# A change to a kernel

A Trainium2 kernel in raw Bass. Each change is traced through the code before it is run; then its result is given, and at the end why.

## The inputs

From the reference program:

~~~python
kernel_name = 'mk_cond_resid_d4_seqx_r8_0f6c89'
~~~

The reference program's inputs, by name, type and shape:

~~~text
x: float32 [16, 128, 256]
cond_2048: float32 [16, 256]
L0_cond_Wq: float32 [128, 128]
L0_cond_Wk: float32 [128, 128]
L0_cond_Wv: float32 [128, 128]
L0_cond_b: float32 [1]
L1_cond_W_ih: float32 [256, 768]
L1_cond_W_hh: float32 [256, 768]
L1_cond_b_ih: float32 [768]
L1_cond_b_hh: float32 [768]
L2_cond_coupling: float32 [256, 256]
L2_cond_bias: float32 [256]
L3_cond_W_emb: float32 [256, 512]
L3_cond_b_emb: float32 [512]
L3_cond_g_norm: float32 [256]
L3_cond_W_qkv: float32 [256, 768]
L3_cond_g_q: float32 [16]
L3_cond_g_k: float32 [16]
L3_cond_W_out: float32 [256, 256]
~~~

## The kernel

This version passes the check below. Parts that the changes do not touch are left out, as marked.

~~~python
import numpy as np
import concourse.bass as bass
import concourse.mybir as mybir
from contextlib import ExitStack
FP32 = mybir.dt.float32
BF16 = mybir.dt.bfloat16
FP16 = mybir.dt.float16
ALU = mybir.AluOpType
ACT = mybir.ActivationFunctionType
AXIS_X = mybir.AxisListType.X
B = 16
T = 128
N = 256
KC = N // 128
SLOT = KC * B
HEADS = 16
D0 = T // HEADS
V0 = 2 * D0 + 1
D3 = N // HEADS
V3 = D3 + 1
GROUPS = 4
NEG = 60000.0
EPS = 1e-6
CLAMP = 20.0
S0_BANK = [(0, 1, 5)[h % 3] for h in range(HEADS - 1)] + [1]
S0_DISTANCE = [4, 2, 4] + [3] * (HEADS - 4) + [2]
S3_BANK = (4, 5, 3, 4)
L0_DRAIN = 6
P_SHIFT = 0.7 / 0.8
def rk4_coefficients():
    dt, eps, beta = 0.01, 0.08, 0.8
    a = [dt / 2, dt / 2, dt, dt / 6]
    def unit(i):
        return [1.0 if j == i else 0.0 for j in range(5)]
    p_stage = [unit(0)]
    for s in range(3):
        c = a[s] * eps
        p_stage.append([unit(0)[i] + c * (unit(s + 1)[i] - beta * p_stage[s][i]) for i in range(5)])
    p_next = unit(0)
    for s, w in enumerate((1, 2, 2, 1)):
        p_next = [p_next[i] + dt * eps / 6 * w * (unit(s + 1)[i] - beta * p_stage[s][i]) for i in range(5)]
    rows = []
    for s in range(4):
        if s < 3:
            own = unit(1)
        else:
            own = [(-unit(1)[i] + unit(2)[i] + 2 * unit(3)[i] + unit(4)[i]) / 3 for i in range(5)]
        rows.append([own[i] - a[s] * p_stage[s][i] + a[s] * unit(s + 1)[i] for i in range(5)])
    return a, rows, p_next
def cond_resid_kernel(nc, x_cbn, x_seq, cond_rows, cond_t, wq_pad, wk_pad, wv_t, b0, w_ih, w_hh, b_ih, b_hh, b_hn,
                      coupling_t, bias_t, w_emb, b_emb, g_norm, w_qkv, g_q, g_k, w_out, identity_in, row_consts_in, select_in, out):
    ctx = ExitStack()
    with ctx:
        def sb(name, shape, dtype=FP32):
            return ctx.enter_context(nc.sbuf_tensor(name, shape, dtype))
        def sem(name):
            return ctx.enter_context(nc.semaphore(name))
        bank = [ctx.enter_context(nc.psum_tensor(f"bank{i}", [128, 512], FP32)) for i in range(8)]
        SEQ = sb("SEQ", [128, (T + 1) * SLOT])
        GI = sb("GI", [128, T * 96])
        seq = SEQ[:].rearrange("p (s k b) -> p s k b", k=KC, b=B)
        gi4 = GI[:].rearrange("p (t j b) -> p t j b", j=6, b=B)
        x_b0 = sb("x_b0", [128, N])
        identity = sb("identity", [128, 128])
        row_consts = sb("row_consts", [128, 9])
        wq_sb = sb("wq_sb", [128, GROUPS, 128]); wk_sb = sb("wk_sb", [128, GROUPS, 128]); wv_sb = sb("wv_sb", [128, T])
# ... lines 67 to 71 left out
        WHH = sb("WHH", [128, 3, KC, 3 * N], BF16); WC = sb("WC", [128, 3, KC, N], BF16)
# ... lines 73 to 79 left out
        k_full = sb("k_full", [128, 2 * N]); k_hi_part = sb("k_hi_part", [128, 2 * N], FP16)
        q_stack = sb("q_stack", [128, 2, GROUPS, N], FP16); k_stack = sb("k_stack", [128, 2, GROUPS, N], FP16)
        v_parts = sb("v_parts", [128, 2, KC, HEADS, V0], FP16)
        negmax0 = sb("negmax0", [128, 4, KC]); rsum0 = sb("rsum0", [128, KC, HEADS])
        probs0 = sb("probs0", [128, 4, KC, N]); probs0_t = sb("probs0_t", [128, 4, 2, KC, N], FP16)
        y_sum = sb("y_sum", [128, KC, HEADS, D0]); y_sb = sb("y_sb", [128, KC, T])
        q_tile = sb("q_tile", [128, 4, 32]); q_clip = sb("q_clip", [128, 32])
# ... lines 87 to 103 left out
        negmax3 = sb("negmax3", [128, 4, 4]); rsum3 = sb("rsum3", [128, HEADS])
        probs3 = probs0[:].rearrange("p a c (j t) -> p a (c j) t", t=T)
        probs3_t = probs0_t[:, 0:2].rearrange("p a w c (j t) -> p a w (c j) t", t=T)
        o_sb = sb("o_sb", [128, N]); o_t = sb("o_t", [128, KC, T]); out_sb = sb("out_sb", [128, N])
        a2_ready = sem("a2_ready")
# ... lines 109 to 153 left out
        p0_ready = sem("p0_ready")
# ... lines 155 to 157 left out
        p_hi_ready = sem("p_hi_ready")
        p_lo_ready = sem("p_lo_ready")
# ... lines 160 to 164 left out
        pv0_ready = sem("pv0_ready")
# ... lines 166 to 170 left out
        q_stacked = sem("q_stacked")
# ... lines 172 to 192 left out
        s0_ready = sem("s0_ready")
# ... lines 194 to 200 left out
        t0_ready = sem("t0_ready")
# ... lines 202 to 227 left out
        a, Rc, Pc = rk4_coefficients()
        def at_least(engine, semaphore, value):
            if not isinstance(value, int) or value > 0:
                engine.wait_ge(semaphore, value)
        def head_before(b, h, back):
            return (b, h - back) if h >= back else (b - 1, h - back + HEADS)
        def l3_batches(engine_type, body):
            body(0)
            with nc.Fori(0, B - 2, engines=(engine_type,)) as u:
                body(u + 1)
            body(B - 1)
        def has_next(b):
            return not (isinstance(b, int) and b == B - 1)
        def l0_slots(engine_type, slot):
            for h in range(HEADS):
                slot(0, 0, h)
            with nc.Fori(0, B // 2 - 1, engines=(engine_type,)) as u:
                for half in range(2):
                    for h in range(HEADS):
                        slot(u * 2 + half + 1, 1 - half, h)
            for h in range(HEADS + L0_DRAIN):
                slot(B - 1, 1, h)
        def C(s):
            return bank[s % 2][:, 0:32]
        Grz = bank[2][:, 0:128].rearrange("p (j w b) -> p j w b", j=4, w=2)
        Gn = bank[3][:, 0:32]
        def QP(s):
            return bank[4 + s % 2][:, 0:32]
        th_ps = bank[6][:, 0:64].rearrange("p (s n) -> p s n", s=2)
        with nc.Block() as block:
            @block.sync
            def _(sp):
# ... lines 260 to 263 left out
                sp.dma_start(wv_sb[:], wv_t).then_inc(first_loaded, 16)
                sp.dma_start(identity[:], identity_in).then_inc(first_loaded, 16)
                sp.dma_start(select_sb[:], select_in).then_inc(first_loaded, 16)
                sp.dma_start(x_b0[:], x_cbn[:, 0]).then_inc(x_loaded, 16)
# ... lines 268 to 284 left out
                    sp.dma_start(out[:, bass.ds(b, 1), :], out_sb[:].unsqueeze(1)).then_inc(out_stored, 16)
                sp.wait_ge(out_stored, 16 * B)
            @block.tensor
            def _(pe):
                mm = nc.tensor.matmul
                pe.wait_ge(first_loaded, 112)
                pe.wait_ge(ones_ready, 1)
                def l0_project(b, pair, w_sb, ready, i):
                    if i == 0 and w_sb is wq_sb:
                        at_least(pe, k_copied, b * 2 + pair)
                        if pair == 0:
                            at_least(pe, v_lo_ready, b)
                            pe.wait_ge(x_loaded, (b + 1) * 16)
                    if i == 0 and w_sb is wk_sb:
                        pe.wait_ge(q_copied, b * 2 + pair + 1)
                    product = mm(bank[4][:, i * N:(i + 1) * N], w_sb[:, 2 * pair + i], x_b0[:], start=(i == 0), stop=True, skip_group_check=True)
                    if i == 1:
                        product.then_inc(ready, 1)
                def l0_project_v(b):
                    pe.wait_ge(k_copied, b * 2 + 2)
                    for kc in range(KC):
                        i = mm(bank[4][:, kc * T:kc * T + T], x_b0[:, kc * 128:kc * 128 + 128], wv_sb[:], start=(kc == 0), stop=True, skip_group_check=True)
                    i.then_inc(v0_ready, 1)
                def l0_pe_slot(b, parity, h):
                    n = b * HEADS + h
                    if h < HEADS:
                        if h % 8 == 0:
                            pe.wait_ge(q_stacked, b * 2 + h // 8 + 1)
                            pe.wait_ge(k_stacked, b * 2 + h // 8 + 1)
                        at_least(pe, p0_ready, n + 1 - S0_DISTANCE[h])
                        rows = slice(32 * (h % 4), 32 * (h % 4) + 32)
                        for qc in range(KC):
                            i = mm(bank[S0_BANK[h]][:, qc * N:(qc + 1) * N], q_stack[rows, parity, h // 4, qc * 128:(qc + 1) * 128], k_stack[rows, parity, h // 4], start=(qc == 0), stop=True, skip_group_check=True)
                        i.then_inc(s0_ready, 1)
                    if h == 0:
                        l0_project_v(b)
                    if not isinstance(n, int) or 3 <= n < B * HEADS + 3:
                        pe.wait_ge(p0_ready, n - 2)
                        at_least(pe, p_lo_ready, n - 4)
                        for kc in range(KC):
                            for qc in range(KC):
                                i = nc.tensor.transpose(bank[2 + (h - 3) % 2][:, kc * N + qc * 128:kc * N + qc * 128 + 128], probs0[:, (h - 3) % 4, qc, kc * 128:kc * 128 + 128], identity[:])
                        i.then_inc(t0_ready, 1)
                    if not isinstance(n, int) or 5 <= n < B * HEADS + 5:
                        hv = (h - 5) % HEADS
                        vp = parity if h >= 5 else 1 - parity
                        bv = b if h >= 5 else b - 1
                        pe.wait_ge(p_lo_ready, n - 4)
                        if hv == 0:
                            pe.wait_ge(v_lo_ready, bv + 1)
                            at_least(pe, y0_taken, bv)
                        for qc in range(KC):
                            for kc in range(KC):
                                for part in range(2):
                                    first, last = kc == 0 and part == 0, kc == KC - 1 and part == 1
                                    i = mm(bank[6 + qc][:, hv * V0:(hv + 1) * V0], probs0_t[:, (h - 5) % 4, part, kc, qc * 128:qc * 128 + 128],
                                           v_parts[:, vp, kc, hv], start=(hv == 0 and first), stop=last, skip_group_check=True)
                        i.then_inc(pv0_ready, 1)
                    if not (isinstance(b, int) and b == B - 1):
                        for pair in range(2):
                            if h in (4 + 6 * pair, 5 + 6 * pair):
                                l0_project(b + 1, pair, wq_sb, qr0_ready, h % 2)
                            if h in (7 + 6 * pair, 8 + 6 * pair):
                                l0_project(b + 1, pair, wk_sb, kr0_ready, 1 - h % 2)
                for pair in range(2):
                    for i in range(2):
                        l0_project(0, pair, wq_sb, qr0_ready, i)
                    for i in range(2):
                        l0_project(0, pair, wk_sb, kr0_ready, i)
                l0_slots(mybir.EngineType.PE, l0_pe_slot)
                pe.wait_ge(weights_loaded, 15 * 16)
                pe.wait_ge(y0_added, B)
                for j in range(4):
                    for k in range(KC):
                        i = mm(bank[6][:, j * B:(j + 1) * B], w_emb_sb[:, k, j * 128:(j + 1) * 128], condT[:, k * B:(k + 1) * B], start=(j == 0 and k == 0), stop=(k == KC - 1), skip_group_check=True)
                i.then_inc(emb_ready, 1)
                pe.wait_ge(y0_added, B)
                with nc.Fori(0, 4, engines=(mybir.EngineType.PE,)) as c:
                    for j in range(6):
                        pe.wait_ge(gi_a if j % 2 == 0 else gi_d, c * 3)
                        for k in range(KC):
                            i = mm(bank[j][:].rearrange("p (t b) -> p t b", b=B), w_ih_sb[:, k, j * 128:(j + 1) * 128], seq[:, bass.ds(c * 32 + 1, 32), k, :], start=(k == 0), stop=(k == KC - 1), skip_group_check=True)
                        i.then_inc(gi_ready, 1)
                pe.wait_ge(splits_ready, 1)
                pe.wait_ge(gi_a, 12)
                pe.wait_ge(gi_d, 12)
                def coupling(t,s,parts,src,first,last):
                    i=0; n=len(parts)*4
                    for w in parts:
                        for m in range(2):
                            for k in range(2):
                                mm=nc.tensor.matmul(bank[s%2][:,m*16:m*16+16],WC[:,w,k,m*128:m*128+128],src[:,s%2,k*16:k*16+16],
                                    start=(first and i==0),stop=(last and i==n-1),skip_group_check=True)
                                i+=1
                    return mm
                def gru_products(dst,chunks,j0):
                    i=0
                    for j in chunks:
                        for w in range(3):
                            for k in range(2):
                                mm=nc.tensor.matmul(dst[:,j-j0],WHH[:,w,k,j*128:j*128+128],h_split[:,k],start=(i==0),stop=(i==len(chunks)*6-1),skip_group_check=True)
                                i+=1
                    return mm
                def gru(tau):
                    pe.wait_ge(hs_ready,tau+1)
                    gru_products(Grz,range(4),0).then_inc(grz_ready,1)
                def gru_n(tau):
                    for j in range(2):
                        dst=Gn[:,j*16:j*16+16]
                        nc.tensor.matmul(dst,bhn3[:,j*128:j*128+128],ones16[:],start=(j==0),stop=False,skip_group_check=True)
                        for w,half in ((0,0),(1,0),(2,0),(0,1),(1,1)):
                            for k in range(2):
                                mm=nc.tensor.matmul(dst,WHH[:,w,k,(4+j)*128:(5+j)*128],h_split[:,k,half],start=False,stop=(j==1 and k==1 and w==1 and half==1),skip_group_check=True)
                    mm.then_inc(gn_ready,1)
                def step(t,g):
                    for s in range(4):
                        pe.wait_ge(th_ready,t*4+s+1)
                        coupling(t,s,(0,1,2),th_hi,True,False)
                        pe.wait_ge(tl_ready,t*4+s+1)
                        coupling(t,s,(0,1),th_lo,False,True).then_inc(c_ready,1)
                        if g and s==0: gru(t+2)
                        if g and s==1: gru_n(t+2)
                pe.wait_ge(bias3,16)
                for tau in range(2):
                    gru(tau); gru_n(tau)
                for t in range(2): step(t,True)
                with nc.Fori(1,(T-2)//2,engines=(mybir.EngineType.PE,)) as t:
                    for uu in range(2): step(t*2+uu,True)
                step(T-2,False); step(T-1,False)
                pe.wait_ge(qc_ready, T + 1)
                for g in range(T // 8):
                    if g % 4 == 0:
                        pe.wait_ge(sq3_ready, g // 4 + 1)
                    for k in range(KC):
                        i = mm(bank[0][:, g:g + 1], sq3[:, k, 8 * g:8 * g + 8].rearrange("p t b -> p (t b)"), mean_ones[:, 0:1], start=(g == 0 and k == 0), stop=(k == KC - 1), skip_group_check=True)
                i.then_inc(ms3_ready, 1)
                pe.wait_ge(rs3_ready, 1)
                nc.tensor.transpose(bank[1][0:T // 8, 0:128], rstd3[:], identity[:]).then_inc(rst3_ready, 1)
                pe.wait_ge(rs_rows_ready, 1)
                for g in range(T // 8):
                    i = mm(bank[2 + g // 4][:, (g % 4) * 128:(g % 4) * 128 + 128], select_sb[:, g], rstd_rows[:], start=(g % 4 == 0), stop=True, skip_group_check=True)
                    if g % 4 == 3:
                        i.then_inc(rsb3_ready, 1)
                pe.wait_ge(xg_ready, 1)
                def l3_project(b):
                    pe.wait_ge(xn_ready, b + 1)
                    at_least(pe, v3_copied, b)
                    for k in range(KC):
                        mm(bank[1][:], xn[:, k], w_qkv_sb[:, k, 0:2 * N], start=(k == 0), stop=(k == KC - 1), skip_group_check=True)
                    for k in range(KC):
                        i = mm(bank[0][:, 0:N], xn[:, k], w_qkv_sb[:, k, 2 * N:], start=(k == 0), stop=(k == KC - 1), skip_group_check=True)
                    i.then_inc(qkv3_ready, 1)
                def l3_head_rows(b):
                    pe.wait_ge(qk3_ready, b + 1)
                    at_least(pe, q3_copied, b)
                    at_least(pe, k3_copied, b)
                    for w in range(2):
                        for g in range(GROUPS):
                            i = nc.tensor.transpose(bank[2 + w][:, g * T:(g + 1) * T], qk_pad[:, w, 4 * g:4 * g + 4].rearrange("p h d -> p (h d)"), identity[:])
                        i.then_inc(qkt3_ready, 1)
                def l3_scores(b, g):
                    at_least(pe, p3_ready, b * GROUPS + (1 if g == 3 else 0))
                    rows = slice(32 * g, 32 * g + 32)
                    for j in range(4):
                        for part in range(2):
                            i = mm(bank[S3_BANK[g]][:, j * T:(j + 1) * T], q3_stack[rows, j], k3_parts[rows, part, j], start=(j == 0 and part == 0), stop=(part == 1), skip_group_check=True)
                    i.then_inc(s3_ready, 1)
                def l3_transposes(b, g):
                    pe.wait_ge(p3_ready, b * GROUPS + g + 1)
                    at_least(pe, p3_lo_ready, b * GROUPS + g - 1)
                    if g == 0:
                        at_least(pe, out_ready, b)
                    for j in range(4):
                        i = nc.tensor.transpose(bank[(6, 2)[g % 2]][:, j * T:(j + 1) * T], probs3[:, g, j], identity[:])
                    i.then_inc(t3_ready, 1)
                def l3_values(b, g):
                    pe.wait_ge(p3_lo_ready, b * GROUPS + g + 1)
                    if g == 0:
                        pe.wait_ge(v3_copied, b + 1)
                        at_least(pe, o3_ready, b)
                    for j in range(4):
                        h = 4 * j + g
                        for part in range(2):
                            for w in range(2):
                                i = mm(bank[7][:, h * V3:(h + 1) * V3], probs3_t[:, g % 2, part, j], v3_parts[:, w, h], start=(h == 0 and part == 0 and w == 0), stop=(part == 1 and w == 1), skip_group_check=True)
                    i.then_inc(pv3_ready, 1)
                def l3_pe_body(b):
# ... lines 472 to 492 left out
                    for k in range(KC):
                        i = nc.tensor.transpose(bank[0][:, k * 128:(k + 1) * 128], o_sb[:, k * 128:(k + 1) * 128], identity[:])
                    i.then_inc(ot3_ready, 1)
                    pe.wait_ge(x3_taken, b + 1)
                    for k in range(KC):
                        mm(bank[6][:, k * 128:(k + 1) * 128], x3_b[:, k], identity[:], start=(k == 0), stop=False, skip_group_check=True)
                    pe.wait_ge(ot3_copied, b + 1)
                    for k in range(KC):
                        i = mm(bank[6][:, 0:N], o_t[:, k], w_out_sb[:, k], start=False, stop=(k == KC - 1), skip_group_check=True)
                    i.then_inc(final_ready, 1)
                l3_project(0)
                l3_head_rows(0)
                l3_batches(mybir.EngineType.PE, l3_pe_body)
            @block.scalar
            def _(act):
                def l0_prepare_q(b, pair):
                    pe_count = b * 2 + pair
                    act.wait_ge(qr0_ready, pe_count + 1)
                    at_least(act, q_stacked, pe_count)
                    nc.scalar.activation(q_full[:], bank[4][:], ACT.Identity, scale=1.0 / float(np.sqrt(D0)), bias=row_consts[:, 0:1])
                    nc.scalar.activation(q_hi_part[:], bank[4][:], ACT.Identity, scale=row_consts[:, 1:2], bias=row_consts[:, 2:3]).then_inc(q_copied, 1)
                def l0_prepare_k(b, pair):
                    act.wait_ge(k_copied, b * 2 + pair + 1)
                    at_least(act, k_stacked, b * 2 + pair)
                    nc.scalar.activation(k_hi_part[:], k_full[:], ACT.Copy, scale=row_consts[:, 3:4]).then_inc(k_hi_ready, 1)
                def l0_prepare_v(b, parity):
                    act.wait_ge(v0_ready, b + 1)
                    at_least(act, pv0_ready, (b - 1) * HEADS)
                    for kc in range(KC):
                        i = nc.scalar.activation(v_parts[:, parity, kc, :, 0:D0], bank[4][:, kc * T:(kc + 1) * T].rearrange("p (h d) -> p h d", d=D0), ACT.Copy)
                    i.then_inc(v_hi_ready, 1)
                def l0_act_slot(b, parity, h):
                    n = b * HEADS + h
                    if h < HEADS:
                        act.wait_ge(m0_ready, n + 1)
                        at_least(act, t0_ready, n - 3)
                        for qc in range(KC):
                            i = nc.scalar.activation(probs0[:, h % 4, qc], bank[S0_BANK[h]][:, qc * N:(qc + 1) * N], ACT.Exp, bias=negmax0[:, h % 4, qc:qc + 1])
                        i.then_inc(p0_ready, 1)
                    if h == 0:
                        l0_prepare_v(b, parity)
                    if not isinstance(n, int) or 3 <= n < B * HEADS + 3:
                        act.wait_ge(t0_ready, n - 2)
                        at_least(act, pv0_ready, n - 6)
                        nc.scalar.activation(probs0_t[:, (h - 3) % 4, 0].rearrange("p c k -> p (c k)"), bank[2 + (h - 3) % 2][:], ACT.Copy).then_inc(p_hi_ready, 1)
                    if not (isinstance(b, int) and b == B - 1):
                        if h in (5, 11):
                            l0_prepare_q(b + 1, h // 11)
                        if h in (9, 15):
                            l0_prepare_k(b + 1, h // 15)
                act.wait_ge(first_loaded, 112)
                for pair in range(2):
                    l0_prepare_q(0, pair)
                    l0_prepare_k(0, pair)
                l0_slots(mybir.EngineType.Activation, l0_act_slot)
                act.wait_ge(gate_bias_ready, 1)
                with nc.Fori(0, 4, engines=(mybir.EngineType.Activation,)) as c:
                    for j in (0, 2, 4):
                        act.wait_ge(gi_ready, c * 6 + j + 1)
                        nc.scalar.activation(gi4[:, bass.ds(c * 32, 32), j, :], bank[j][:].rearrange("p (t b) -> p t b", b=B), ACT.Identity, bias=gate_bias[:, j:j + 1]).then_inc(gi_a, 1)
                A=nc.scalar.activation
                def gates(tau):
                    act.wait_ge(a2_ready,tau+1)
                    A(trz[:],gsum[:,1],ACT.Tanh,scale=0.5).then_inc(trz_ready,1)
                def omzs(tau):
                    act.wait_ge(trz_ready,tau+1)
                    A(omz[:],trz[:,32:64],ACT.Copy,scale=-0.5,bias=0.5).then_inc(omz_ready,1)
                def cand(tau):
                    act.wait_ge(npre_ready,tau+1)
                    A(ncand[:],npre[:],ACT.Tanh).then_inc(n_ready,1)
                def hhi(tau):
                    act.wait_ge(h_ready,tau+2)
                    A(h_split[:,:,0,:],h_tile[:],ACT.Copy).then_inc(hh_ready,1)
                def drives(t):
                    act.wait_ge(drive_ready,t+1)
                    for i,c in enumerate((a[0],a[2],a[3])):
                        x=A(dscaled[:,i],drive[:],ACT.Copy,scale=c)
                    x.then_inc(dsc_ready,1)
                def step(t,g,prep):
                    for s in range(4):
                        act.wait_ge(q_ready,t*4+s+1)
                        A(th_hi[:,s%2],QP(s),ACT.Tanh).then_inc(th_ready,1)
                        A(th_ps[:,s%2],QP(s),ACT.Tanh).then_inc(t_ready,1)
                        if s==0:
                            if g: hhi(t+1)
                            act.wait_ge(qc_ready,t+1)
                            qv=q_clip[:]
                        else: qv=QP(s)
                        A(qsq[:,s%2],qv,ACT.Square).then_inc(sq_done,1)
                        if s==0:
                            act.wait_ge(p_ready,t+1)
                            A(kp[:,1],p_tile[:],ACT.Copy,scale=Rc[1][0]).then_inc(kp_ready,1)
                            A(kp[:,2],p_tile[:],ACT.Copy,scale=Rc[2][0])
                            A(kp[:,3],p_tile[:],ACT.Copy,scale=Rc[3][0]).then_inc(kp_ready,1)
                            A(kp[:,4],p_tile[:],ACT.Copy,scale=Pc[0])
                        if s==3 and g: cand(t+2)
                        A(pterm[:,s],qv,ACT.Copy,scale=Pc[s+1]).then_inc(pterm_ready,1)
                        if s==2 and g:
                            gates(t+2)
                            omzs(t+2)
                        if s==3 and prep: drives(t+1)
                act.wait_ge(init,1)
                for tau in range(2):
# ... lines 596 to 598 left out
                with nc.Fori(1,(T-2)//2,engines=(mybir.EngineType.Activation,)) as t:
                    for uu in range(2): step(t*2+uu,True,True)
                step(T-2,False,True); step(T-1,False,False)
                act.wait_ge(rst3_ready, 1)
                nc.scalar.activation(rstd_rows[:], bank[1][0:T // 8, 0:128], ACT.Copy).then_inc(rs_rows_ready, 1)
                def l3_norm(b):
                    act.wait_ge(xg_ready, 1)
                    at_least(act, qkv3_ready, b)
                    for k in range(KC):
                        i = nc.scalar.activation(xn[:, k], xg[:, :, k, bass.ds(b, 1)].rearrange("p t o -> p (t o)"), ACT.Identity, scale=gain_shift[:, k, bass.ds(b, 1)], bias=gain_shift[:, 2 + k, bass.ds(b, 1)])
                    i.then_inc(xn_ready, 1)
                def l3_squares(b):
                    act.wait_ge(qkv3_ready, b + 1)
                    at_least(act, qk_sum_ready, b)
                    nc.scalar.activation(qk_sq[:].rearrange("p w h d -> p (w h d)"), bank[1][:], ACT.Square).then_inc(qk_sq_ready, 1)
                def l3_copy_v(b):
                    act.wait_ge(qkv3_ready, b + 1)
                    act.wait_ge(qk_g_ready, b + 1)
                    at_least(act, pv3_ready, b * GROUPS)
                    nc.scalar.activation(v3_parts[:, 0, :, 0:D3], bank[0][:, 0:N].rearrange("p (h d) -> p h d", d=D3), ACT.Copy).then_inc(v3_hi_ready, 1)
                def l3_row_highs(b):
                    act.wait_ge(qkt3_ready, 2 * b + 1)
                    nc.scalar.activation(q3_hi_part[:].rearrange("p g t -> p (g t)"), bank[2][:], ACT.Copy, scale=row_consts[:, 8:9]).then_inc(q3_hi_ready, 1)
                    act.wait_ge(qkt3_ready, 2 * b + 2)
                    nc.scalar.activation(k3_parts[:, 0].rearrange("p g t -> p (g t)"), bank[3][:], ACT.Copy, scale=float(D3 ** -0.5)).then_inc(k3_hi_ready, 1)
                def l3_exponentials(b, g):
                    n = b * GROUPS + g
                    act.wait_ge(m3_ready, n + 1)
                    at_least(act, t3_ready, n - 3)
                    for j in range(4):
                        i = nc.scalar.activation(probs3[:, g, j], bank[S3_BANK[g]][:, j * T:(j + 1) * T], ACT.Exp, bias=negmax3[:, g, j:j + 1])
                    i.then_inc(p3_ready, 1)
                def l3_prob_highs(b, g):
                    n = b * GROUPS + g
                    act.wait_ge(t3_ready, n + 1)
                    at_least(act, pv3_ready, n - 1)
                    nc.scalar.activation(probs3_t[:, g % 2, 0].rearrange("p j t -> p (j t)"), bank[(6, 2)[g % 2]][:], ACT.Copy).then_inc(p3_hi_ready, 1)
                def l3_act_body(b):
                    if has_next(b):
# ... lines 638 to 651 left out
                    act.wait_ge(ot3_ready, b + 1)
                    nc.scalar.activation(o_t[:].rearrange("p k t -> p (k t)"), bank[0][:, 0:N], ACT.Copy).then_inc(ot3_copied, 1)
                l3_norm(0)
                l3_squares(0)
# ... lines 656 to 659 left out
            def _(pool):
                nc.gpsimd.memset(v_parts[:, :, :, :, 2 * D0:], 1.0).then_inc(ones_ready, 1)
                def l0_stack(b, parity):
                    for pair in range(2):
                        for full, hi_part, stack, ready, stacked in ((q_full, q_hi_part, q_stack, q_copied, q_stacked), (k_full, k_hi_part, k_stack, k_hi_ready, k_stacked)):
                            pool.wait_ge(ready, b * 2 + pair + 1)
                            at_least(pool, s0_ready, (b - 1) * HEADS)
                            nc.gpsimd.tensor_tensor(stack[:, parity, 2 * pair:2 * pair + 2].rearrange("p g n -> p (g n)"), full[:], hi_part[:], ALU.subtract).then_inc(stacked, 1)
                l0_stack(0, 0)
                l0_stack(1, 1)
# ... lines 670 to 679 left out
                for source, parts in ((WHHf, WHH), (WCf, WC), (bhn, bhnp)):
                    for w in range(3):
                        part = parts[:, w]
                        nc.gpsimd.tensor_copy(part, source[:]).then_inc(pool_setup, 1)
                        done += 1
                        pool.wait_ge(pool_setup, done)
                        if w < 2:
                            nc.gpsimd.tensor_tensor(source[:], source[:], part, ALU.subtract).then_inc(pool_setup, 1)
                            done += 1
                            pool.wait_ge(pool_setup, done)
# ... lines 690 to 702 left out
                G=nc.gpsimd.tensor_tensor
                def xs(t):
                    return SEQ[:,bass.ds((t+1)*32,32)]
                def hlo(tau):
                    pool.wait_ge(hh_ready,tau+2)
                    G(h_split[:,:,1,:],h_tile[:],h_split[:,:,0,:],ALU.subtract).then_inc(hs_ready,1)
                def ncomb(tau):
                    pool.wait_ge(omz_ready,tau+1); pool.wait_ge(n_ready,tau+1)
                    G(hz[:],ncand[:],omz[:],ALU.mult).then_inc(hz_done,1)
                def addh(tau):
                    G(xs(tau),xs(tau),h_tile[:],ALU.add).then_inc(x2_done,1)
                def mkdrive(t):
                    G(drive[:],xs(t),biasT[:],ALU.add).then_inc(drive_ready,1)
                def step(t,g,prep):
                    for s in range(4):
                        if s==3 and g: ncomb(t+2)
                        if s==0:
                            if g: hlo(t+1)
# ... lines 721 to 726 left out
                        if s>0: pool.wait_ge(psum_done,t*4+s)
                        if s==2 and prep: pool.wait_ge(x2_done,t+2)
                        G(pacc[:,s],(kp[:,4] if s==0 else pacc[:,s-1]),pterm[:,s],ALU.add).then_inc(psum_done,1)
                        if s==1:
                            if prep: addh(t+1)
# ... lines 732 to 739 left out
                with nc.Fori(1,(T-2)//2,engines=(mybir.EngineType.Pool,)) as t:
                    for uu in range(2): step(t*2+uu,True,True)
                step(T-2,False,True); step(T-1,False,False)
                pool.wait_ge(qc_ready,T+1)
                G(xs(T-1),xs(T-1),q_clip[:],ALU.add).then_inc(x3_done,1)
                pool.wait_ge(me3_ready, 1)
                nc.gpsimd.tensor_tensor(rstd3[:], mean_eps[:], minus_half[:, 0:T // 8], ALU.pow).then_inc(rs3_ready, 1)
                def l3_head_norms(b):
                    pool.wait_ge(qk_mean_ready, b + 1)
                    nc.gpsimd.tensor_tensor(qk_rstd[:].rearrange("p w h -> p (w h)"), qk_mean[:].rearrange("p w h -> p (w h)"), minus_half[:, 0:2 * HEADS], ALU.pow).then_inc(qk_rstd_ready, 1)
                def l3_pool_body(b):
                    at_least(pool, final_ready, b)
                    pool.wait_ge(x3_done, T + 1)
                    nc.gpsimd.tensor_copy(x3_b[:], seq[:, 1:, :, bass.ds(b, 1)].rearrange("p t k o -> p k (t o)")).then_inc(x3_taken, 1)
                    if has_next(b):
                        l3_head_norms(b + 1)
# ... lines 756 to 758 left out
            def _(dve):
# ... lines 760 to 763 left out
                    i = nc.vector.tensor_scalar(mask_rows[:, 4 * b:4 * b + 4], mask_rows[:, 4 * b:4 * b + 4], row_consts[:, 6:7], row_consts[:, 7:8], ALU.mult, ALU.add)
                i.then_inc(dve_setup, 1)
                dve.wait_ge(dve_setup, 2)
                def l0_mask_k(b, pair):
                    dve.wait_ge(kr0_ready, b * 2 + pair + 1)
                    at_least(dve, k_stacked, b * 2 + pair)
                    nc.vector.scalar_tensor_tensor(out=k_full[:].rearrange("p (g n) -> p g n", g=2), in0=bank[4][:].rearrange("p (g n) -> p g n", g=2), scalar=k_const[:],
                                                   in1=mask_rows[:, bass.ds(b, 1), :].broadcast_to([128, 2, N]), op0=ALU.add, op1=ALU.mult).then_inc(k_copied, 1)
                def l0_value_lows(b, parity):
                    dve.wait_ge(v_hi_ready, b + 1)
                    for kc in range(KC):
                        i = nc.vector.tensor_tensor(v_parts[:, parity, kc, :, D0:2 * D0], bank[4][:, kc * T:(kc + 1) * T].rearrange("p (h d) -> p h d", d=D0), v_parts[:, parity, kc, :, 0:D0], ALU.subtract)
                    i.then_inc(v_lo_ready, 1)
                def l0_take(b):
                    dve.wait_ge(pv0_ready, (b + 1) * HEADS)
                    at_least(dve, y0_added, b)
                    for qc in range(KC):
                        out_cols = bank[6 + qc][:, 0:HEADS * V0].rearrange("p (h v) -> p h v", v=V0)
                        nc.vector.reciprocal(rsum0[:, qc], out_cols[:, :, 2 * D0])
                        i = nc.vector.tensor_reduce(y_sum[:, qc], out_cols[:, :, 0:2 * D0].rearrange("p h (w d) -> p h d w", w=2), AXIS_X, ALU.add)
                    i.then_inc(y0_taken, 1)
                def l0_add(b):
                    dve.wait_ge(y0_taken, b + 1)
                    nc.vector.tensor_tensor(y_sb[:].rearrange("p c (h d) -> p (c h) d", d=D0), y_sum[:].rearrange("p c h d -> p (c h) d"),
                                            rsum0[:].rearrange("p c h -> p (c h)").unsqueeze(2).broadcast_to([128, KC * HEADS, D0]), ALU.mult).then_inc(l0_tail, 1)
                    dve.wait_ge(l0_tail, b + 1)
                    dve.wait_ge(seq_loaded, 16)
                    x_b = seq[:, 1:, :, bass.ds(b, 1)].rearrange("p t k o -> p k (t o)")
                    nc.vector.tensor_tensor(x_b, x_b, y_sb[:], ALU.add).then_inc(y0_added, 1)
                def l0_dve_slot(b, parity, h):
                    n = b * HEADS + h
                    if h < HEADS:
                        dve.wait_ge(s0_ready, n + 1)
                        nc.vector.tensor_reduce(negmax0[:, h % 4], bank[S0_BANK[h]][:].rearrange("p (c k) -> p c k", c=KC), AXIS_X, ALU.max, negate=True).then_inc(m0_ready, 1)
                    if h == 1:
                        l0_value_lows(b, parity)
                    if h % HEADS == 5 and not (isinstance(n, int) and n == 5):
                        l0_take(b - 1 if h < HEADS else b)
                    if not isinstance(n, int) or 4 <= n < B * HEADS + 4:
                        dve.wait_ge(p_hi_ready, n - 3)
                        m = (h - 4) % 4
                        nc.vector.tensor_tensor(probs0_t[:, m, 1].rearrange("p c k -> p (c k)"), bank[2 + m % 2][:], probs0_t[:, m, 0].rearrange("p c k -> p (c k)"), ALU.subtract).then_inc(p_lo_ready, 1)
                    if h == 6 and not (isinstance(b, int) and b == 0):
                        l0_add(b - 1)
                    if h == HEADS + 5:
                        l0_add(b)
                    if not (isinstance(b, int) and b == B - 1):
                        if h in (8, 14):
                            l0_mask_k(b + 1, h // 14)
                for pair in range(2):
                    l0_mask_k(0, pair)
                l0_slots(mybir.EngineType.DVE, l0_dve_slot)
                dve.wait_ge(weights_loaded, 15 * 16)
                dve.wait_ge(emb_ready, 1)
                nc.vector.tensor_scalar(b_emb1[:], b_emb_sb[:], 1.0, None, ALU.add).then_inc(dve_setup, 1)
                dve.wait_ge(dve_setup, 3)
                for j in range(4):
                    if j < 2:
                        i = nc.vector.tensor_scalar(gain_shift[:, j], bank[6][:, j * B:(j + 1) * B], b_emb1[:, j:j + 1], g_norm_sb[:, j:j + 1], ALU.add, ALU.mult)
                    else:
                        i = nc.vector.tensor_scalar(gain_shift[:, j], bank[6][:, j * B:(j + 1) * B], b_emb_sb[:, j:j + 1], None, ALU.add)
                i.then_inc(dve_setup, 1)
                dve.wait_ge(gate_bias_ready, 1)
                with nc.Fori(0, 4, engines=(mybir.EngineType.DVE,)) as c:
                    for j in (1, 3, 5):
                        dve.wait_ge(gi_ready, c * 6 + j + 1)
                        nc.vector.tensor_scalar(gi4[:, bass.ds(c * 32, 32), j, :], bank[j][:].rearrange("p (t b) -> p t b", b=B), gate_bias[:, j:j + 1], None, ALU.add).then_inc(gi_d, 1)
                V=nc.vector
                stt=lambda o,i0,sc,i1,op0=ALU.mult,op1=ALU.add: V.scalar_tensor_tensor(out=o,in0=i0,scalar=sc,in1=i1,op0=op0,op1=op1)
                def gis(tau,j0,n): return GI[:,bass.ds(tau*96+j0*16,n*16)]
                def g_rz(tau):
                    dve.wait_ge(grz_ready,tau+1)
                    V.tensor_tensor(gsum[:,0].rearrange("p (j b)->p j b",b=16),Grz[:,:,0,:],gis(tau,0,4).rearrange("p (j b)->p j b",b=16),ALU.add).then_inc(ga_done,1)
                def g_rz2(tau):
                    dve.wait_ge(ga_done,tau+1)
                    V.tensor_tensor(gsum[:,1].rearrange("p (j b)->p j b",b=16),Grz[:,:,1,:],gsum[:,0].rearrange("p (j b)->p j b",b=16),ALU.add).then_inc(a2_ready,1)
                v3=lambda ap: ap.rearrange("p (j b)->p j b",b=16)
                def g_m(tau):
                    dve.wait_ge(gn_ready,tau+1); dve.wait_ge(trz_ready,tau+1)
                    stt(nmul[:],trz[:,0:32],1.0,Gn,ALU.add,ALU.mult).then_inc(nmul_done,1)
                def g_npre(tau):
                    dve.wait_ge(nmul_done,tau+1)
                    stt(npre[:],nmul[:],0.5,gis(tau,4,2)).then_inc(npre_ready,1)
                hv=h_tile[:].rearrange("p k b -> p (k b)")
                def g_zh(tau):
                    stt(hdiff[:],trz[:,32:64],1.0,hv,ALU.add,ALU.mult).then_inc(zh_done,1)
                def g_h(tau,first=False):
                    dve.wait_ge(zh_done,tau+1); dve.wait_ge(hz_done,tau+1)
                    if not first: dve.wait_ge(x2_done,tau)
                    stt(hv,hdiff[:],0.5,hz[:]).then_inc(h_ready,1)
                def r0init(t):
                    dve.wait_ge(p_ready,t+1); dve.wait_ge(dsc_ready,t+1)
                    stt(rinit[:,0],p_tile[:],Rc[0][0],dscaled[:,0]).then_inc(rinit0,1)
                def step(t,g,prep):
                    def tl(s):
                        dve.wait_ge(t_ready,t*4+s+1)
                        V.tensor_tensor(th_lo[:,s%2],th_ps[:,s%2],th_hi[:,s%2],ALU.subtract).then_inc(tl_ready,1)
                    def mkbase(s):
                        dve.wait_ge(rs_done,t*4+s+1); dve.wait_ge(cube_ready,t*4+s+1)
                        stt(base[:,s%2],qcube[:,s%2],-a[s]/3,rlin[:,s]).then_inc(base_done,1)
                    def cube(s):
                        dve.wait_ge(sq_done,t*4+s+1)
                        V.tensor_tensor(qcube[:,s%2],qsq[:,s%2],(q_clip[:] if s==0 else q_tile[:,s]),ALU.mult).then_inc(cube_ready,1)
                    def upd(s):
                        dve.wait_ge(base_done,t*4+s+1); dve.wait_ge(c_ready,t*4+s+1)
                        stt(QP(s+1),C(s),a[s],base[:,s%2]).then_inc(q_ready,1)
                        stt(q_tile[:,(s+1)%4],C(s),a[s],base[:,s%2]).then_inc(qs_ready,1)
                    def rt(j,i,src):
                        return stt(rlin[:,j],q_clip[:] if i==0 else q_tile[:,i],Rc[j][i+1],src[:,j])
                    dve.wait_ge(psum_done,t*4)
                    V.tensor_scalar(p_tile[:],pacc[:,3],20.-.875,-20.-.875,ALU.min,ALU.max).then_inc(p_ready,1)
# ... lines 875 to 924 left out
                V.tensor_copy(q_tile[:,0],condT[:]).then_inc(qs_ready,1)
                V.tensor_copy(hv,condT[:]).then_inc(h_ready,1)
                dve.wait_ge(h_ready,1)
                V.tensor_copy(r1[:,0:1],condT[:,0:1]).then_inc(init,1)
# ... lines 929 to 939 left out
                for c in range(4):
                    part = seq[:, 1 + 32 * c:33 + 32 * c]
                    nc.vector.tensor_tensor(sq3[:, :, 32 * c:32 * c + 32].rearrange("p k t b -> p t k b"), part, part, ALU.mult).then_inc(sq3_ready, 1)
                dve.wait_ge(ms3_ready, 1)
                nc.vector.tensor_scalar(mean_eps[:], bank[0][:, 0:T // 8], EPS, None, ALU.add).then_inc(me3_ready, 1)
# ... lines 945 to 949 left out
                def l3_head_means(b):
                    dve.wait_ge(qk_sq_ready, b + 1)
                    nc.vector.tensor_reduce(qk_sum[:].rearrange("p w h -> p (w h)"), qk_sq[:].rearrange("p w h d -> p (w h) d"), AXIS_X, ALU.add).then_inc(qk_sum_ready, 1)
                    dve.wait_ge(qk_sum_ready, b + 1)
                    nc.vector.tensor_scalar(qk_mean[:], qk_sum[:], 1.0 / D3, EPS, ALU.mult, ALU.add).then_inc(qk_mean_ready, 1)
                def l3_head_gain(b):
                    dve.wait_ge(qk_sq_ready, b + 1)
                    at_least(dve, qk3_ready, b)
                    nc.vector.tensor_tensor(qk_g[:].rearrange("p w h d -> p (w h d)"), bank[1][:], g_qk_sb[:].rearrange("p w h d -> p (w h d)"), ALU.mult).then_inc(qk_g_ready, 1)
                def l3_head_scale(b):
                    dve.wait_ge(qk_rstd_ready, b + 1)
                    dve.wait_ge(qk_g_ready, b + 1)
                    at_least(dve, qkt3_ready, 2 * b)
                    nc.vector.tensor_tensor(qk_pad[:].rearrange("p w h (r d) -> p (w h) r d", d=D3), qk_g[:].rearrange("p w h d -> p (w h) d").unsqueeze(2).broadcast_to([128, 2 * HEADS, 2, D3]),
                                            qk_rstd[:].rearrange("p w h -> p (w h)").unsqueeze(2).unsqueeze(3).broadcast_to([128, 2 * HEADS, 2, D3]), ALU.mult).then_inc(qk3_ready, 1)
                def l3_value_lows(b):
                    dve.wait_ge(v3_hi_ready, b + 1)
                    nc.vector.tensor_tensor(v3_parts[:, 1, :, 0:D3], bank[0][:, 0:N].rearrange("p (h d) -> p h d", d=D3), v3_parts[:, 0, :, 0:D3], ALU.subtract).then_inc(v3_copied, 1)
                def l3_row_lows(b):
                    dve.wait_ge(q3_hi_ready, b + 1)
                    nc.vector.tensor_tensor(q3_stack[:].rearrange("p g t -> p (g t)"), bank[2][:], q3_hi_part[:].rearrange("p g t -> p (g t)"), ALU.subtract).then_inc(q3_copied, 1)
                    dve.wait_ge(k3_hi_ready, b + 1)
                    nc.vector.scalar_tensor_tensor(out=k3_parts[:, 1].rearrange("p g t -> p (g t)"), in0=bank[3][:], scalar=float(D3 ** -0.5), in1=k3_parts[:, 0].rearrange("p g t -> p (g t)"),
                                                   op0=ALU.mult, op1=ALU.subtract).then_inc(k3_copied, 1)
                def l3_maxima(b, g):
                    n = b * GROUPS + g
                    dve.wait_ge(s3_ready, n + 1)
                    nc.vector.tensor_reduce(negmax3[:, g], bank[S3_BANK[g]][:].rearrange("p (c k) -> p c k", c=4), AXIS_X, ALU.max, negate=True).then_inc(m3_ready, 1)
                def l3_prob_lows(b, g):
                    n = b * GROUPS + g
                    dve.wait_ge(p3_hi_ready, n + 1)
                    nc.vector.tensor_tensor(probs3_t[:, g % 2, 1].rearrange("p j t -> p (j t)"), bank[(6, 2)[g % 2]][:], probs3_t[:, g % 2, 0].rearrange("p j t -> p (j t)"), ALU.subtract).then_inc(p3_lo_ready, 1)
# ... lines 982 to 1012 left out
def kernel(**inputs):
    import concourse.bacc as bacc
    from concourse.bass_utils import run_bass_kernel_spmd
    def by_feature(v):
        return v.reshape(KC, 128, -1).transpose(1, 0, 2)
    def padded(w):
        p = np.zeros((T, GROUPS, 4, 32), w.dtype)
        for i in range(3):
            p[..., i * D0:(i + 1) * D0] = w.T.reshape(T, GROUPS, 4, D0)
        return p.reshape(T, GROUPS, 128)
# ... lines 1023 to 1039 left out
    rows = np.tile(consts, (4, 1)).astype(np.float32)
# ... lines 1041 to 1061 left out
    for name, a in arrays.items():
        ins[f"in_{name}_dram"] = np.ascontiguousarray(a)
        args[name] = nc.dram_tensor(f"in_{name}_dram", a.shape, mybir.dt.from_np(a.dtype), kind="ExternalInput").ap()
    out = nc.dram_tensor("out_0_dram", [B, T, N], FP32, kind="ExternalOutput").ap()
# ... lines 1066 to 1069 left out
~~~

## The check

Each version is built for the chip and then run in the instruction-level simulator with its race detector on. The run must end, and the outputs must be finite and agree with the reference within bounds. A version can fail by a data race, a semaphore race, a deadlock, NaN or inf, wrong values, a read of memory that it has not written, or a refusal by the build. The simulator fills memory that was never written with NaN and refuses most reads of bytes that still belong to an earlier tile.

## Change 1, to the kernel above

~~~diff
--- before.py
+++ after.py
@@ -339,6 +339,8 @@
                                     first, last = kc == 0 and part == 0, kc == KC - 1 and part == 1
                                     i = mm(bank[6 + qc][:, hv * V0:(hv + 1) * V0], probs0_t[:, (h - 5) % 4, part, kc, qc * 128:qc * 128 + 128],
                                            v_parts[:, vp, kc, hv], start=(hv == 0 and first), stop=last, skip_group_check=True)
+                        if hv < HEADS - 1:
+                            mm(bank[7][:, HEADS * V0:512], q_stack[:, 0, 0, 0:128], q_stack[:, 0, 0, 0:512 - HEADS * V0], start=False, stop=True, skip_group_check=True)
                         i.then_inc(pv0_ready, 1)
                     if not (isinstance(b, int) and b == B - 1):
                         for pair in range(2):
~~~

### Trace

1. The diff has one hunk, in `l0_pe_slot`, inside the PV block. When `hv < HEADS - 1` it issues an extra matmul into `bank[7][:, HEADS * V0:512]`, with `q_stack[:, 0, 0, 0:128]` stationary, `q_stack[:, 0, 0, 0:512 - HEADS * V0]` moving and `start=False`. Semaphore `pv0_ready` is still incremented by `i`, which is the preceding real matmul.

2. Shapes. `V0 = 2*8+1 = 17`, so `HEADS * V0 = 272` and the output is 240 fp32 columns, bytes 1088 to 2048 of the bank. `q_stack` is `[128, 2, GROUPS, N]` in FP16 with N = 256, so columns 0:128 and 0:240 fit. K = 128, M = 128 and both operands are fp16 in SBUF, so the forms are legal.

3. Does the extra output disturb the real sums in bank 7? Real outputs occupy columns 0 to 271. The Trainium skill's PSUM page says that a matmul without `first_mm` clears no bits and sets them only on its own columns. The `start` at `hv == 0` clears the bank's bits first, so the first extra product overwrites and later ones add, all in columns 272 to 511. `l0_take` reads `bank[6 + qc][:, 0:HEADS * V0]` only, so those sums stay intact.

4. Can the extra write collide with the DVE read of bank 7? `l0_take(b)` waits `pv0_ready >= (b+1)*16`. The last extra product is at hv = 14, and hv = 15 adds none. The TensorE page states that matmuls complete in program order, so the increment from hv = 15 covers it. The next batch starts behind `at_least(pe, y0_taken, bv)`. This access is ordered on both sides.

5. `then_inc` sits on `i` although one matmul follows it. That signals the real product, as before, but the extra read of `q_stack` is not covered by its own slot's `pv0_ready`; the following slot's increment covers it.

6. First read. In batch 0, slot 5 (hv = 0), PE has already waited `q_stacked >= 1` at h = 0, and `l0_stack(0, 0)` wrote all 128 partitions of groups 0:2 at parity 0. The bytes are initialised.

7. Who rewrites `q_stack[:, 0, 0]`? The Pool writes `stack[:, parity, 2 * pair:2 * pair + 2]` for even batches, guarded by `pool.wait_ge(ready, b * 2 + pair + 1)` and `at_least(pool, s0_ready, (b - 1) * HEADS)`. Scores of batch b read `q_stack[rows, parity, ...]`, so the guard is sized for a parity buffer last read by scores two batches earlier. The new read always takes index 0, during odd batches too.

8. Trip by hand, batch 1 (parity 1), with the Pool preparing batch 2 at parity 0. PE issues `l0_project(2, 0, wq_sb, ...)` at h = 4 and 5, giving `qr0_ready = 5`. ACT at slot 5 runs `l0_prepare_q(2, 0)` and raises `q_copied` to 5. The Pool write then needs `q_copied >= 5` and `s0_ready >= 16`; the latter was met at the end of batch 0. It writes `q_stack[:, 0, 0:2]`.

9. Is that write ordered against the extra reads? In slot 5 the PV block precedes the projection, so the hv = 0 read finishes before `qr0_ready` rises. From slot 6 (hv = 1) on, the read follows that increment. In slots 6 and 7 PE waits on `p0_ready`, `p_lo_ready` and, at h = 7, `q_copied`; none is raised by the Pool's stacking. PE's own `q_stacked` wait comes only at `h % 8 == 0`: at h = 8 it asks for `1*2 + 1 + 1 = 4`, while the batch 2 write brings 5.

10. Could a later link order the slot 6 read before the write? That would need the Pool to wait on something PE raises after slot 6, and `l0_stack` waits only on the two counts in step 8. The Pool lines that drive the later batches are partly left out. ACT at slot 11 waits `q_stacked >= 5` in `l0_prepare_q(2, 1)`, so the write falls in this stretch and is not deferred past the batch.

11. Other trips. In even batches the Pool writes parity 1, so index 0 is safe. Batches 3 through 13 repeat the conflict; batch 15 prepares no successor.

12. The bank 7 write closes through `y0_taken` and the hv = 15 increment. The fault is the read of `q_stack[:, 0, 0]` in odd batches, unordered with the Pool's rewrite for the next even batch. No value reaches an output from it and no new wait can hang. The forecast is a data race on SBUF, first met in batch 1 around slot 6.

Verdict before the run: it fails with a data race (chance of passing: 4 in 100).

### Result

The version failed with a data race.

~~~text
RaceCondition: Single-core race (core 0)
WRITE(q_stack) without proper synchronization with prior op READ(q_stack) which is PE instruction #403, but this WRITE is only synchronized with PE instructions through #294.
Prior Instruction I-702 :  PE Matmult out=[dt.float32@bank7_set+272:[[512, 128], [1, 240]]] in=[dt.float16@q_stack_set:[[2048, 128], [1, 240]], dt.float16@q_stack_set:[[2048, 128], [1, 128]]] start_tensor_calc=False stop_tensor_calc=True tile_size=(128, 128) tile_position=(0, 0) 
Current Instruction I-4227 :  PL TensorTensor wait:S[s0_ready]>=R[Pool_tmp_4224] out=[dt.float16@q_stack_set:[[2048, 128], [1, 512]]] in=[dt.float32@q_full_set:[[512, 128], [1, 512]], dt.float16@q_hi_part_set:[[512, 128], [1, 512]]] op=AluOpType.subtract  update:S[q_stacked]++1
~~~

## Trying a fix

Step 9 found this fault. I-702, PE #403, is the extra matmul's `q_stack` read, by count in batch 1's slot 12; Pool write I-4227 is ordered only through PE #294, slot 5's `qr0_ready` product. A repair must read the current batch's `parity` buffer, not index 0.

~~~diff
--- before.py
+++ after.py
@@ -341,5 +341,5 @@
                                            v_parts[:, vp, kc, hv], start=(hv == 0 and first), stop=last, skip_group_check=True)
                         if hv < HEADS - 1:
-                            mm(bank[7][:, HEADS * V0:512], q_stack[:, 0, 0, 0:128], q_stack[:, 0, 0, 0:512 - HEADS * V0], start=False, stop=True, skip_group_check=True)
+                            mm(bank[7][:, HEADS * V0:512], q_stack[:, parity, 0, 0:128], q_stack[:, parity, 0, 0:512 - HEADS * V0], start=False, stop=True, skip_group_check=True)
                         i.then_inc(pv0_ready, 1)
                     if not (isinstance(b, int) and b == B - 1):
~~~

Groups 0:2 of the buffer of batch b, which hold all that the extra matmul reads, are filled before the `q_stacked` wait at h = 0 passes. Its rewrite for b + 2 needs `q_copied`, hence projections in slots 4 and 5 of batch b + 1, after slot 15's last extra read. The `s0_ready` guard alone would miss that read. Slots 0 to 3 also read the current batch's buffer, in its filled groups 0:2. No count changes; the remaining risk is a second fault that the race hid in later batches. Chance of passing: 93 in 100.

The patched version passed the check.

The pass confirms that reading the `parity` buffer removes the reported race and that no second fault appears; the patched version was not run on a chip. The patch cures the fault: it adds no wait, keeps the extra matmul and gives up no part of the change. The cause's "must read the current batch's `parity` buffer" is too strong, since an extra matmul that reads an operand which nothing rewrites during the loop would not race either. A Pool wait for all of batch 1's index 0 reads would instead deadlock: in slot 13 PE waits `q_copied` for 6, which ACT raises only after `q_stacked` has reached 5, and that count comes from the Pool write itself.

## Why change 1 failed

The deciding rule is the checker's: a write must be synchronized with prior reads of the same bytes. Before the change, scores alone read `q_stack`, and the increment of `s0_ready` at h = 15 followed the last of them, so `at_least(pool, s0_ready, (b - 1) * HEADS)` protected the refill.

No output is at stake: `l0_take` reads columns 0 to 271 of bank 7, and the Trainium skill's PSUM page has accumulation act element by element, so a torn operand stays in the spare columns.

The trace in hindsight. Steps 8 and 9 decide the case, and they hold. Step 12's "around slot 6" names the first unordered read, while the reported pair lies in slot 12 of the same batch, since PE had run ahead.

The failing run settles step 10's doubt about the left-out Pool lines: they add no wait that orders the reported write after the read. Step 12's claim that no value reaches an output rests on the printed readers of bank 7; no run shows it.

To carry over. When a dummy or extra matmul borrows a double-buffered operand at a fixed index, check the refill's waits against the new reads in the batches of the other parity. A guard sized for the original readers need not cover them, even if the product is discarded.
